# A change to a kernel

A Trainium2 kernel in raw Bass. Each change is traced through the code before it is run; then its result is given, and at the end why.

## The inputs

The reference program's inputs, by name, type and shape:

~~~text
L0_attn_x: float32 [8, 256, 128]
L0_attn_norm_w: float32 [128]
L0_attn_in_proj_w: float32 [772, 128]
L0_attn_conv_w: float32 [256, 4]
L0_attn_conv_b: float32 [256]
L0_attn_A_log: float32 [4]
L0_attn_D: float32 [4]
L0_attn_dt_bias: float32 [4]
L0_attn_out_proj_w: float32 [128, 256]
L0_ffn_norm_gamma: float32 [128]
L0_ffn_slot_norm_gamma: float32 [128]
L0_ffn_slot_embeds: float32 [8, 64, 128]
L0_ffn_w1: float32 [8, 128, 512]
L0_ffn_b1: float32 [8, 512]
L0_ffn_w2: float32 [8, 512, 128]
L0_ffn_b2: float32 [8, 128]
L0_c: float32 [8, 128]
L0_wmod: float32 [128, 768]
~~~

## The kernel

This version passes the check below. Parts that the changes do not touch are left out, as marked.

~~~python
import concourse.bass as bass
from concourse import mybir
from contextlib import ExitStack
def kernel_body(
    nc: bass.Bass,
    x: bass.AP,
    norm_w: bass.AP,
    in_proj_w: bass.AP,
    conv_w: bass.AP,
    conv_b: bass.AP,
    A_log: bass.AP,
    D: bass.AP,
# ... lines 13 to 24 left out
):
# ... lines 26 to 29 left out
    B, L, DM = x.shape
    H = A_log.shape[0]
    DI = out_proj_w.shape[1]
    HD = DI // H
    TAPS = conv_w.shape[1]
    E, S, _ = slot_embeds.shape
    HID = w1.shape[2]
    P = 128
    CT = DI // P
# ... lines 39 to 42 left out
    BP = 2
# ... lines 44 to 54 left out
    with ctx:
        def sb(name, shape, dt=fp32):
            return ctx.enter_context(nc.sbuf_tensor(name, shape, dt))
        per_pass = {}
        def sem(name, count=1):
            per_pass[name] = count
            return name, [ctx.enter_context(nc.semaphore(f"{name}_{j}")) for j in range(2)]
        def wait(eng, s, j, it, k=None):
            name, sems = s
            n = per_pass[name]
            eng.wait_ge(sems[j], it * n + (n if k is None else k))
# ... lines 66 to 69 left out
        ident = sb("ident", [P, P])
# ... lines 71 to 85 left out
        diag_d = spare[:, 0, :, :]
# ... lines 87 to 94 left out
        d_col = sb("d_col", [P, CT])
# ... lines 96 to 117 left out
        combT = sb("combT", [P, B, MT, L])
# ... lines 119 to 135 left out
        dv = two("dv", [P, 8, TP * H])
        Q = two("Q", [P, TP, P], bf16)
        ksm = two("ksm", [P, W], bf16)
        rsm = two("rsm", [P, H, W], bf16)
        gm = two("gm", [P, BP, 3, P])
        seg_e = two("seg_e", [P, 3, 512])
        seg_m = two("seg_m", [P, 3, 512])
# ... lines 143 to 148 left out
        lt_sb = [t[:, 0:NT, :] for t in seg_e]
        e_disp = [t[:, 0:NT, :] for t in seg_m]
# ... lines 151 to 154 left out
        s_c, s_vec, s_wmod, s_wmod_b, s_w, s_dt, s_wo, s_se, s_small = [
            ctx.enter_context(nc.semaphore(n))
# ... lines 157 to 160 left out
        s_act0 = ctx.enter_context(nc.semaphore("s_act0"))
# ... lines 162 to 186 left out
        ksm_done = sem("ksm_done")
        rsm_in = sem("rsm_in", 16)
        g_ps = sem("g_ps", 2)
        g_done = sem("g_done", 2)
        xht_ps = sem("xht_ps", 2)
        dtx_done = sem("dtx_done", 2)
        seg_ps = sem("seg_ps", 6)
        seg_done = sem("seg_done", 6)
        m_done = sem("m_done", 6)
        y_ps = sem("y_ps", 2)
        yg_done = sem("yg_done", 2)
        o_ps = sem("o_ps", 2)
        var2_done = sem("var2_done", 2)
        var_root_done = sem("var_root_done", 2)
        h2_done = sem("h2_done", 2)
        ms2_done = sem("ms2_done", 2)
        ms_root_done = sem("ms_root_done", 2)
# ... lines 204 to 226 left out
        eoT = seg_e[0][:, 0:2, :].rearrange("p a (b e s) -> p (a b) e s", e=2, s=S)
# ... lines 228 to 244 left out
        N_VEC, N_SMALL = 16 * 6, 16 * (3 + H)
        POOL_IDENT, POOL_IDENT_B, POOL_ALL = 2, 12, 16
        POOL_SE = POOL_ALL + 2
        PE_C, PE_MOD, PE_VEC, PE_W, PE_ROWS, PE_WO, PE_SE = 1, (2, 5), 3, 4, 6, 7, 8
        DVE_C, DVE_CS, DVE_VEC, DVE_G, DVE_ROWS, DVE_GATED = 1, 3, 4, 5, 7, 11
        ACT_TANH = 1
        ACT_WIN = ACT_TANH + 2
        ACT_SE = ACT_WIN + MT
        ACT_SE_UNIT = ACT_SE + 1
        ACT_WO = ACT_SE_UNIT + 1
        ACT_SN = ACT_WO + 1
        ACT_RSM = ACT_SN + 1
        def pipeline(eng, visits, once=()):
            todo = sorted([(p + UNIT_AT[j + 2 * it], n, j, it) for n, (p, _) in enumerate(visits)
                           for it in range(PASSES) for j in range(2)]
                          + [(p, n, None, None) for n, (p, _) in enumerate(once)])
            for _, n, j, it in todo:
                if j is None:
                    once[n][1]()
                    continue
                visits[n][1](j, it)
# ... lines 266 to 271 left out
        def _(sp):
# ... lines 273 to 283 left out
            sp.dma_start(dtb_row[:, :],
                         dt_bias.rearrange("(o h) -> o h", o=1).broadcast_to((P, H))).then_inc(s_small, 16)
            sp.dma_start(expA_row[:, :],
                         A_log.rearrange("(o h) -> o h", o=1).broadcast_to((P, H))).then_inc(s_small, 16)
            for h in range(H):
                sp.dma_start(d_col[(h % 2) * HD:(h % 2 + 1) * HD, h // 2:h // 2 + 1],
                             D[h:h + 1].rearrange("(o h) -> o h", o=1).broadcast_to((HD, 1))).then_inc(s_small, 16)
# ... lines 291 to 293 left out
            def load_mods(j, it):
                m0 = 2 if it == 0 else 0
                for bi in range(BP):
                    sp.dma_start(mods_bc[j][:, bi, m0:5, :].rearrange("p m d -> p (m d)"),
                                 mod_dram[bass.ds(it * 2 * BP + (j * BP + bi), 1), m0 * P:5 * P].broadcast_to((P, (5 - m0) * P))
# ... lines 299 to 314 left out
            def send_parts(j, it):
                wait(sp, ksm_done, j, it)
                if j == 1 and it == 0:
                    sp.wait_ge(s_act0, ACT_RSM)
                wait_before(sp, y_ps, j, it)
                sp.dma_start(rsm[j][0:3, :, :], ksm[j][PART_ROW:PART_ROW + 3 * H, :]).then_inc(rsm_in[1][j], 16)
# ... lines 321 to 342 left out
        def _(pool):
            nc.gpsimd.memset(ones_sq[:, :], 1.0).then_inc(s_pool, 1)
            pool.wait_ge(s_pool, 1)
            nc.gpsimd.affine_select(out=ident[:, :], in_=ones_sq[:, :], compare_op=ALU.is_equal, fill=0.0, base=0,
# ... lines 347 to 356 left out
            nc.gpsimd.tensor_copy(ident_b[:, :], ident[:, :]).then_inc(s_pool, 1)
            nc.gpsimd.tensor_single_scalar(neg_ident[:, :], ident[:, :], -SHIFT, ALU.mult).then_inc(s_pool, 1)
            nc.gpsimd.affine_select(out=future[:, :], in_=future[:, :], compare_op=ALU.is_ge, fill=-1e30, base=0,
                                    pattern=[[1, P]], channel_multiplier=-1).then_inc(s_pool, 1)
            nc.gpsimd.tensor_tensor(blk[:, 0, :], ident[:, PART_ROW:PART_ROW + H],
                                    ident[:, PART_ROW + H:PART_ROW + 2 * H], ALU.add).then_inc(s_pool, 1)
            pool.wait_ge(s_pool, 15)
            nc.gpsimd.tensor_tensor(blk[:, 1, :], blk[:, 0, :],
                                    ident[:, PART_ROW + 2 * H:PART_ROW + 3 * H], ALU.add).then_inc(s_pool, 1)
            def slot_roots():
                pool.wait_ge(s_act0, ACT_SE)
# ... lines 368 to 371 left out
                def visit(j, it):
                    wait(pool, done, j, it, k)
                    nc.gpsimd.tensor_scalar(root[j][:, tiles], src(j)[:, tiles],
                                            (LN_EPS, RMS_EPS, NORM_FLOOR ** 2 / DM)[kind], None,
                                            ALU.max if kind == 2 else ALU.add).then_inc(own[1][j], 1)
                    at = 2 if ready is root_done and kind == 1 else k
                    wait(pool, own, j, it, at)
                    nc.gpsimd.tensor_tensor(root[j][:, tiles], root[j][:, tiles], neg_half[:, tiles], ALU.pow
                                            ).then_inc(ready[1][j], 1)
                return visit
            def var_root(bi):
                return inverse_root(0, var2_done, pool_own_var, var_root_done, variances, bi + 1, of_batch(bi))
            def ms_root(bi):
                return inverse_root(2, ms2_done, pool_own_ms, ms_root_done, mean_squares, bi + 1, of_batch(bi))
            def add_basis(j, it):
                wait(pool, h_done, j, it)
                wait(pool, mods_in, j, it)
                for bi in range(BP):
                    t = slice(bi * NT, (bi + 1) * NT)
                    q = nc.gpsimd.tensor_tensor(basis[j][:, t, :], hh[j][:, t, :],
                                                mods_bc[j][:, bi, 2, :].unsqueeze(1).broadcast_to((P, NT, P)), ALU.mult)
# ... lines 393 to 397 left out
            mean_squares = lambda j: ms[j][:, :]
            def gate_weights(j, it):
                if it == 0:
                    pool.wait_ge(s_act0, ACT_WO)
                wait_before(pool, o_ps, j, it)
                for bi in range(BP):
                    q = nc.gpsimd.tensor_tensor(wo_gated[j][:, bi, :, :], woT[:, :, :],
                                                mods_bc[j][:, bi, 2, :].unsqueeze(1).broadcast_to((P, CT, P)), ALU.mult)
                q.then_inc(basis_done[1][j], 1)
            var_root1 = inverse_root(0, var_done, pool_own, root_done, variances, 1, slice(0, TP))
            ms_root1 = inverse_root(1, ms_done, pool_own, root_done, mean_squares, 1, slice(0, TP))
            visits = [(-23.59, var_root1), (-14.84, ms_root1), (-0.21, add_basis), (3.06, gate_weights),
                      (15.9, var_root(0)), (55.17, var_root(1)), (56.18, ms_root(0)), (56.2, ms_root(1))]
            pipeline(pool, visits, once=[(-12.0, slot_roots)])
            for j in range(2):
                wait(pool, slotsT_done, j, PASSES - 1)
            nc.gpsimd.memset(eo[:, :, :, P:P + 1], 1.0).then_inc(s_eo_ones, 1)
        @block.tensor
        def _(pe):
            def mm(o, lhsT, rhs, start=True, stop=True):
                return nc.tensor.matmul(o, lhsT, rhs, start=start, stop=stop)
            pe.wait_ge(s_pool, POOL_IDENT)
            pe.wait_ge(s_c, 16)
            nc.tensor.transpose(bank[0][:, P:P + B], c_nat[:, :], ident[0:B, 0:B]).then_inc(s_pe0, 1)
# ... lines 422 to 425 left out
            def first_mods(j):
                o = bank[5 + j][:, :].rearrange("p (b m d) -> p b m d", b=BP, m=2)
                for bi in range(BP):
                    b = j * BP + bi
                    nc.tensor.matmul(o[:, bi, :, :].rearrange("p m d -> p (m d)"), cs[:, b:b + 1].broadcast_to((P, P)),
                                     wmod_sb[:, 0:2 * P], start=bi == 0, stop=False, skip_group_check=True)
                nc.tensor.matmul(o[:, :, 1, :], one.broadcast_to((P, P)), one.unsqueeze(1).broadcast_to((P, BP, P)),
# ... lines 433 to 435 left out
            nc.tensor.transpose(bank[0][:, 0:VR], vec_nat[:, :], ident[0:VR, 0:VR]).then_inc(s_pe0, 1)
            pe.wait_ge(s_w, 16)
            for n in range(ROW_BLOCKS):
                q = nc.tensor.transpose(bank[1 + n // 4][:, tile_cols(n % 4)], w_nat[:, n, :], ident[:, :])
            pe.wait_ge(s_dt, 16)
            nc.tensor.transpose(bank[2][:, 2 * P:2 * P + H], dt_nat[:, :], ident[0:H, 0:H]).then_inc(s_pe0, 1)
# ... lines 442 to 444 left out
            mm(bank[7][0:B, P:2 * P], one.broadcast_to((P, B)), one.broadcast_to((P, P)), start=False)
            mm(bank[4][0:B, 0:3 * P], cs[:, :], wmod_sb[:, 3 * P:6 * P], stop=False)
            mm(bank[4][0:B, P:2 * P], one.broadcast_to((P, B)), one.broadcast_to((P, P)), start=False)
            mm(bank[7][:, 3 * P:3 * P + B], wmod_sb[:, tile_cols(5)], cs[:, :]).then_inc(s_pe0, 1)
            def t_wo():
                pe.wait_ge(s_dve0, DVE_ROWS)
                pe.wait_ge(s_wo, 16)
                for k in range(CT):
                    q = nc.tensor.transpose(bank[7][:, tile_cols(k)], wo_nat[:, tile_cols(k)], ident[:, :])
                q.then_inc(s_pe0, 1)
            def t_slot_embeds():
                pe.wait_ge(s_act0, ACT_SE_UNIT)
                for m in range(MT):
                    q = nc.tensor.transpose(bank[4][:, tile_cols(m)], se_nat[:, m, :], ident[:, :])
                q.then_inc(s_pe0, 1)
            pe.wait_ge(s_pool, POOL_ALL)
            def t_xn(j, it):
                wait(pe, xn_done, j, it)
                wait_before(pe, comb_done, j, it)
                if j == 1 and it == 0:
                    pe.wait_ge(s_act0, ACT_WO)
                for t in range(TP):
                    q = nc.tensor.transpose(bank[4 * j + 3][:, tile_cols(t)], xntok[j][:, t, 0:P], ident[:, :])
                q.then_inc(xnT_ps[1][j], 1)
            def t_xn2(bi):
                def visit(j, it):
                    wait(pe, xn2_done, j, it, bi + 1)
                    for n in range(NT):
                        q = nc.tensor.transpose(bank[4 * j + bi][:, L + n * P:L + (n + 1) * P],
                                                xn2tok[j][:, bi * NT + n, 0:P], ident[:, :])
                    q.then_inc(xn2T_ps[1][j], 1)
                return visit
            def project1(j, it):
                b0, b1, b2, b3 = bank[4 * j:4 * j + 4]
                wait(pe, xnT_done, j, it)
                if it == 0:
                    pe.wait_ge(s_act0, (ACT_WIN, ACT_SN)[j])
                for t in range(TP):
                    q = mm(b3[:, t * H:(t + 1) * H], xnT[j][:, tile_cols(t)], winT[:, DT0:ROWS])
# ... lines 484 to 497 left out
            def scores(j, it):
                wait(pe, xbc_done, j, it)
                for bi in range(BP):
                    wait(pe, conv_done, j, it, bi + 1)
                    o = bank[4 * j + bi]
                    t0 = bi * L
                    mm(o[:, 0:L], BT[j][:, t0:t0 + P], CTr[j][:, t0:t0 + L])
                    mm(o[:, L:L + P], BT[j][:, t0 + P:t0 + L], CTr[j][:, t0 + P:t0 + L]).then_inc(g_ps[1][j], 1)
            def running_sums(j, it):
# ... lines 507 to 509 left out
                mm(o[:, 0:TP * H], causal[:, :], dv[j][:, WD, :], stop=False)
                w4 = dv[j][:, WD, :].rearrange("p (b n h) -> p b n h", b=BP, n=NT)
                o4 = o[:, 0:TP * H].rearrange("p (b n h) -> p b n h", b=BP, n=NT)
# ... lines 513 to 519 left out
            def t_xh(j, it):
                for bi in range(BP):
                    wait(pe, g_done, j, it, bi + 1)
                    wait(pe, silu_done, j, it, 4)
                    for n in range(NT):
                        for k in range(CT):
                            t = bi * NT + n
                            q = nc.tensor.transpose(bank[4 * j + bi][:, tile_cols(n * CT + k)],
                                                    xhT[j][:, k, tile_cols(t)], ident[:, :])
                    q.then_inc(xht_ps[1][j], 1)
            def segment(f):
                def visit(j, it):
# ... lines 532 to 538 left out
                    if f >= 2:
                        wait(pe, seg_done, j, it, f - 1)
                    if g < 2:
                        mm(o[:, :], ksm[j][:, bi * L:bi * L + P],
                           rsm[j][:, 2 * g:2 * g + 2, bi * L:(bi + 1) * L], stop=False)
                        mm(o[:, :].rearrange("p (h t) -> p h t", h=2)[:, :, 0:P], ident_b[:, :],
                           future[:, :].unsqueeze(1).broadcast_to((P, 2, P)), start=False).then_inc(seg_ps[1][j], 1)
                    else:
                        mm(o[:, :], ksm[j][:, bi * L + P:bi * L + L],
                           rsm[j][:, :, bi * L + P:(bi + 1) * L], stop=False)
                        mm(o[:, :].rearrange("p (h t) -> p h t", h=H), ident_b[:, :],
                           future[:, :].unsqueeze(1).broadcast_to((P, H, P)), start=False).then_inc(seg_ps[1][j], 1)
                return visit
            def y_of(bi):
                def visit(j, it):
                    wait(pe, dtx_done, j, it, bi + 1)
                    for k in range(CT):
                        mm(bank[4 * j + bi][:, k * L:(k + 1) * L], diag_d[:, k, :], xhT[j][:, k, bi * L:(bi + 1) * L],
                           stop=False)
                        if k == 0:
                            wait(pe, m_done, j, it, 3 * bi + 3)
                        for h in (2 * k, 2 * k + 1):
                            o = bank[4 * j + bi][(h % 2) * HD:(h % 2 + 1) * HD, k * L:(k + 1) * L]
                            mm(o, dtx[j][:, bi * NT, h * HD:(h + 1) * HD],
                               seg_m[j][:, k, (h % 2) * L:(h % 2 + 1) * L], start=False, stop=False)
                            q = mm(o[:, P:L], dtx[j][:, bi * NT + 1, h * HD:(h + 1) * HD],
                                   seg_m[j][:, 2, tile_cols(h)], start=False)
                    q.then_inc(y_ps[1][j], 1)
                return visit
            def project_out(bi):
                def visit(j, it):
                    wait(pe, yg_done, j, it, bi + 1)
                    wait(pe, basis_done, j, it)
                    for n in range(NT):
                        t = bi * NT + n
                        for k in range(CT):
                            q = mm(bank[4 * j + bi][:, tile_cols(n)], xhT[j][:, k, tile_cols(t)], wo_gated[j][:, bi, k, :],
                                   start=k == 0, stop=k == CT - 1)
                    q.then_inc(o_ps[1][j], 1)
# ... lines 578 to 582 left out
            def logits(bi):
                def visit(j, it):
                    wait(pe, xn2T_done, j, it, bi + 1)
                    if bi:
                        wait(pe, comb_done, j, it, 2)
                    else:
                        wait(pe, seg_done, j, it)
                    for n in range(NT):
                        mm(by_token(j, bi, n)[:, :], xn2T[j][:, tile_cols(bi * NT + n)],
                           snT[:, :]).then_inc(lt_ps[1][j], 1)
                return visit
            def t_logits(bi):
                def visit(j, it):
                    if bi:
                        wait(pe, slotsT_done, j, it, bi)
                    else:
                        wait(pe, xn2T_done, j, it, 2)
                    wait(pe, lt_done, j, it, 2 * bi + 2)
                    for m in range(MT):
                        o = by_slot(j, bi, m // 2)
                        for n in range(NT):
                            at = (m % 2) * L + n * P
                            q = nc.tensor.matmul(o[:, at:at + P], lt_sb[j][:, n, tile_cols(m)], ident[:, :],
                                                 is_transpose=True, start=at == 0, stop=at == 512 - P,
                                                 skip_group_check=True)
                        if m % 2:
                            q.then_inc(ls_ps[1][j], 1)
                return visit
            def shifts(bi):
                def visit(j, it):
                    wait(pe, rshift_done, j, it, bi + 1)
                    wait(pe, cshift_done, j, it, bi + 1)
                    for n in range(NT):
                        for m in range(MT):
                            q = nc.tensor.matmul(by_token(j, bi, n)[:, tile_cols(m)],
                                                 cshift[j][:, m:m + 1].broadcast_to((P, P)), neg_ident[:, :],
                                                 start=False, stop=True, skip_group_check=True)
                        q.then_inc(shift_ps[1][j], 1)
                    for m2 in range(2):
                        for n in range(NT):
                            q = nc.tensor.matmul(by_slot(j, bi, m2)[:, :].rearrange("p (m t) -> p m t", m=2)[:, :, tile_cols(n)],
                                                 rshift[j][:, n:n + 1].broadcast_to((P, P)),
                                                 neg_ident[:, :].unsqueeze(1).broadcast_to((P, 2, P)),
                                                 start=False, stop=True, skip_group_check=True)
                        q.then_inc(shift_ps[1][j], 1)
                return visit
            def fill_slots(bi):
                def visit(j, it):
                    wait(pe, disp_done, j, it, 2 * bi + 2)
                    for m in range(MT):
                        o = by_token(j, bi, m // 2)[:, (m % 2) * (P + 1):(m % 2 + 1) * (P + 1)]
                        for n in range(NT):
                            q = mm(o, e_disp[j][:, n, tile_cols(m)], xn2tok[j][:, bi * NT + n, :],
                                   start=n == 0, stop=n == NT - 1)
                        if m % 2:
                            q.then_inc(slots_ps[1][j], 1)
                return visit
            def t_slots(bi):
                def visit(j, it):
                    wait(pe, slots_done, j, it, bi + 1)
                    wait(pe, comb_done, j, it, 2 * bi + 2)
                    for m in range(MT):
                        q = nc.tensor.transpose(bank[4 * j + 2][:, tile_cols(m)], slots[j][:, m, :], ident[:, :])
                    q.then_inc(slotsT_ps[1][j], 1)
                return visit
            visits = [(-11.85, t_xn), (-8.25, project1), (-5.29, project2), (4.92, project3), (7.52, scores),
# ... lines 649 to 678 left out
            def t_outputs(it):
# ... lines 680 to 683 left out
                for b in range(B):
                    q = nc.tensor.transpose(bank[6 + b // 4][:, tile_cols(b % 4)],
                                            eoT[:, b, :, :].rearrange("p e s -> p (e s)"), ident[:, :])
# ... lines 687 to 714 left out
        def _(act):
            A = nc.scalar.activation
# ... lines 717 to 719 left out
            A(cs_t[:, :], cT[:, :], ACT.Tanh, scale=0.5).then_inc(s_act0, 1)
# ... lines 721 to 731 left out
            def rsm_rows(j):
                act.wait_ge(s_pool, POOL_ALL)
                return A(rsm[j][:, :, :], blk[:, 1, :].unsqueeze(2).broadcast_to((P, H, W)), ACT.Copy)
            rsm_rows(0)
            def slot_squares():
                act.wait_ge(s_se, 16)
                for m in range(MT):
                    A(se_sq[:, :], se_nat[:, m, :], ACT.Square, scale=float(DM) ** -0.5,
                      accum_out=se_ss[:, m:m + 1]).then_inc(s_act0, 1)
                    act.wait_ge(s_act0, ACT_SE - MT + m + 1)
            def scale_win():
# ... lines 743 to 745 left out
                A(winT[:, 0:512], bank[1][:, :], ACT.Identity, scale=w).then_inc(s_act0, 1)
                A(winT[:, 512:ROWS], bank[2][:, 0:ROWS - 512], ACT.Identity, scale=w).then_inc(s_act0, 1)
            def unit_slots():
                act.wait_ge(s_pool, POOL_SE)
                for m in range(MT):
                    q = A(se_nat[:, m, :], se_nat[:, m, :], ACT.Identity, scale=se_r[:, m:m + 1])
                q.then_inc(s_act0, 1)
            def copy_wo():
                act.wait_ge(s_pe0, PE_WO)
                A(woT[:, :, :], bank[7][:, 0:CT * P].rearrange("p (k d) -> p k d", k=CT), ACT.Copy).then_inc(s_act0, 1)
            def copy_sn():
                act.wait_ge(s_dve0, DVE_G)
                act.wait_ge(s_pe0, PE_SE)
                A(snT[:, :], bank[4][:, :], ACT.Identity, scale=g_all[:, :]).then_inc(s_act0, 1)
            def small_rows():
                act.wait_ge(s_small, N_SMALL)
                A(expA_t[:, :], expA_row[:, :], ACT.Exp)
                for k in range(CT):
                    A(diag_d[:, k, :], ident[:, :], ACT.Identity, scale=d_col[:, k:k + 1])
            def mods(j, it, bi):
                return bass.ds(it * 2 * BP + j * BP + bi, 1)
            def squares(j, unused, tiles):
                for t in tiles:
                    q = A(unused[:, t, 0:P], hh[j][:, t, :], ACT.Square, scale=float(DM) ** -0.5,
                          accum_out=ms[j][:, t:t + 1])
                return q
            def mean_squares1(j, it):
                wait(act, h_done, j, it)
                squares(j, xntok[j], range(TP)).then_inc(ms_done[1][j], 1)
            def mean_squares2(bi):
                def visit(j, it):
                    wait(act, h2_done, j, it, bi + 1)
                    squares(j, xn2tok[j], range(bi * NT, (bi + 1) * NT)).then_inc(ms2_done[1][j], 1)
                return visit
            def copy_xnT(j, it):
                wait(act, xnT_ps, j, it)
                A(xnT[j][:, :], bank[4 * j + 3][:, :], ACT.Copy).then_inc(xnT_done[1][j], 1)
            def copy_xn2T(bi):
                def visit(j, it):
                    wait(act, xn2T_ps, j, it, bi + 1)
                    A(xn2T[j][:, bi * L:(bi + 1) * L], bank[4 * j + bi][:, L:2 * L], ACT.Copy
                      ).then_inc(xn2T_done[1][j], 1)
                return visit
            def first_tap(j, it):
                for k in range(CT):
                    wait(act, proj_ps, j, it, k + 2)
                    A(xcT[j][:, k, :], bank[4 * j + k][:, :], ACT.Identity, bias=vecT[:, RCB + k:RCB + k + 1],
                      scale=convw[:, k, TAPS - 1:TAPS]).then_inc(xbc_done[1][j], 1)
                wait(act, proj_ps, j, it, 4)
                A(BT[j][:, :], bank[4 * j + 2][:, :], ACT.Copy).then_inc(xbc_done[1][j], 1)
            def exp_dt(j, it):
                wait(act, nabs_done, j, it)
                A(dv[j][:, EDT, :], dv[j][:, NABS, :], ACT.Exp).then_inc(edt_done[1][j], 1)
            def copy_c(j, it):
                wait(act, proj_ps, j, it, 5)
                A(CTr[j][:, :], bank[4 * j + 3][:, :], ACT.Copy).then_inc(xbc_done[1][j], 1)
            def silu_z(k):
                def visit(j, it):
                    wait(act, z_ps, j, it, k + 1)
                    A(zsT[j][:, k, :], bank[4 * j + 2 + k][:, :], ACT.Silu).then_inc(silu_done[1][j], 1)
                return visit
            def silu_x(k):
                def visit(j, it):
                    wait(act, conv_done, j, it, k + 1)
                    A(xhT[j][:, k, :], xcT[j][:, k, :], ACT.Silu).then_inc(silu_done[1][j], 1)
                return visit
            def copy_scores(j, it):
                for bi in range(BP):
                    wait(act, g_ps, j, it, bi + 1)
                    A(gm[j][:, bi, :, :].rearrange("p n t -> p (n t)"), bank[4 * j + bi][:, 0:3 * P], ACT.Copy
                      ).then_inc(g_done[1][j], 1)
            def copy_parts(j, it):
                wait(act, parts_ps, j, it)
                A(ksm[j][:, :], bank[4 * j + 2][:, :].bitcast(bf16)[:, 0:W], ACT.Copy).then_inc(ksm_done[1][j], 1)
            def decay(f):
                def visit(j, it):
                    wait(act, seg_ps, j, it, f + 1)
                    if f >= 3:
                        wait(act, m_done, j, it, f - 2)
                    A(seg_e[j][:, f % 3, :], bank[4 * j + 2 + f % 2][:, :], ACT.Exp).then_inc(seg_done[1][j], 1)
                return visit
            def copy_logits(bi):
                def visit(j, it):
                    for n in range(NT):
                        wait(act, lt_ps, j, it, 2 * bi + n + 1)
                        A(lt_sb[j][:, n, :], bank[4 * j + (2, 0)[bi] + n][:, :], ACT.Copy).then_inc(lt_done[1][j], 1)
                return visit
            def exps(bi):
                def visit(j, it):
                    for n in range(NT):
                        wait(act, shift_ps, j, it, 4 * bi + n + 1)
                        A(e_disp[j][:, n, :], bank[4 * j + (2, 0)[bi] + n][:, :], ACT.Exp).then_inc(disp_done[1][j], 1)
                    for m2 in range(2):
                        wait(act, shift_ps, j, it, 4 * bi + NT + m2 + 1)
                        A(combT[:, mods(j, it, bi), 2 * m2:2 * m2 + 2, :].rearrange("p b m t -> p (b m t)"),
                          bank[4 * j + (0, 2)[bi] + m2][:, :], ACT.Exp).then_inc(comb_done[1][j], 1)
                return visit
            def copy_slotsT(bi):
                def visit(j, it):
                    wait(act, slotsT_ps, j, it, bi + 1)
                    A(slotsT[:, :, mods(j, it, bi), :].rearrange("p e b s -> p e (b s)"),
                      bank[4 * j + 2][:, :].rearrange("p (e s) -> p e s", e=E),
                      ACT.Identity, scale=vecT[:, RG:RG + 1]).then_inc(slotsT_done[1][j], 1)
                return visit
            visits = [(-22.63, mean_squares1), (-5.87, copy_xnT), (-2.21, exp_dt), (-2, first_tap),
# ... lines 851 to 856 left out
            pipeline(act, visits, once=[(-20.0, scale_win), (-19.5, slot_squares), (-7.2, unit_slots), (-7.0, small_rows), (-5.0, copy_wo),
                                        (-4.5, copy_sn), (-1.5, lambda: rsm_rows(1).then_inc(s_act0, 1))])
            def gelus(it):
                for j in range(2):
                    for k in range(HC):
                        wait(act, hid_ps, j, it, k + 1)
                        wait_before(act, eoT_ps, j, it)
                        A(act_h[j][k // 2][:, k % 2, :], bank[k][:, :], ACT.Gelu,
                          bias=vecT[:, bass.ds(it * 2 * HC + (RB1 + j * HC + k), 1)]).then_inc(gelu_done[1][j], 1)
            def copy_eo(it):
                for g in range(2):
                    act.wait_ge(eo_ps, it * 2 + (g + 1))
                    A(eo[:, 4 * g:4 * g + 4, bass.ds(it, 1), 0:P].rearrange("p b m d -> p b (m d)"),
# ... lines 870 to 876 left out
        def _(dve):
# ... lines 878 to 886 left out
            dve.wait_ge(s_act0, ACT_TANH)
            step0(V.scalar_tensor_tensor(cs[:, :], cs_t[:, :], 1.0, cT[:, :], ALU.add, ALU.mult))
            step0(V.tensor_scalar(cs[:, :], cs[:, :], 0.5, None, ALU.mult))
# ... lines 890 to 909 left out
            def statistics1(j, it):
                wait(dve, x_in, j, it)
                statistics_of(j, it, 0, range(TP), own_norm1, var_done)
            def statistics2(bi):
                def visit(j, it):
                    statistics_of(j, it, 1, range(bi * NT, (bi + 1) * NT), own_rest, var2_done)
                    wait(dve, var2_done, j, it, bi + 1)
                    wait(dve, mods_in, j, it)
                    centre(j, it, 1, [bi], own_rest)
                return visit
# ... lines 920 to 948 left out
            def centre(j, it, layer, batches, own):
                for bi in batches:
                    for t in range(bi * NT, (bi + 1) * NT):
                        q = V.scalar_tensor_tensor(hh[j][:, t, :], layer_input(layer, j, it, t), mv[j][:, t, 0:1],
                                                   mod_of(j, it, bi, 3 * layer + 1), ALU.subtract, ALU.mult)
                step(j, it, q, own)
            def modulation(j, it, layer, batches):
                for bi in batches:
                    for t in range(bi * NT, (bi + 1) * NT):
                        q = V.scalar_tensor_tensor(hh[j][:, t, :], hh[j][:, t, :], root[j][:, t:t + 1],
                                                   mod_of(j, it, bi, 3 * layer), ALU.mult, ALU.add)
                return q
            def centre1(j, it):
# ... lines 962 to 967 left out
            def modulate1(j, it):
                wait(dve, root_done, j, it, 1)
                modulation(j, it, 0, range(BP)).then_inc(h_done[1][j], 1)
            def modulate2(bi):
                def visit(j, it):
                    wait(dve, var_root_done, j, it, bi + 1)
                    modulation(j, it, 1, [bi]).then_inc(h2_done[1][j], 1)
                return visit
            def unit1(j, it):
                wait(dve, root_done, j, it, 2)
                for t in range(TP):
                    q = V.tensor_scalar(xntok[j][:, t, 0:P], hh[j][:, t, :], root[j][:, t:t + 1], None, ALU.mult)
                q.then_inc(xn_done[1][j], 1)
            def unit2(bi):
                def visit(j, it):
                    wait(dve, ms_root_done, j, it, bi + 1)
                    for t in range(bi * NT, (bi + 1) * NT):
                        q = V.tensor_scalar(xn2tok[j][:, t, 0:P], hh[j][:, t, :], root[j][:, t:t + 1], None, ALU.mult)
                    q.then_inc(xn2_done[1][j], 1)
                return visit
            def dt_in(j, it):
                wait(dve, proj_ps, j, it, 1)
                d = dv[j]
                step(j, it, V.tensor_tensor(d[:, VV, :].rearrange("p (t h) -> p t h", h=H),
                                            bank[4 * j + 3][:, 0:TP * H].rearrange("p (t h) -> p t h", h=H),
                                            dtb_row[:, :].unsqueeze(1).broadcast_to((P, TP, H)), ALU.add))
                V.scalar_tensor_tensor(d[:, NABS, :], d[:, VV, :], -1.0, d[:, VV, :], ALU.mult, ALU.min
                                       ).then_inc(nabs_done[1][j], 1)
            def softplus_steps(j, it):
# ... lines 997 to 1000 left out
                yield V.tensor_tensor(d[:, U, :], d[:, U, :], d[:, EDT, :], ALU.mult)
                yield V.tensor_tensor(d[:, U2, :], d[:, U, :], d[:, U, :], ALU.mult)
                yield V.tensor_scalar(d[:, PP, :], d[:, U2, :], ATANH_TERMS[0], None, ALU.mult)
                for term in ATANH_TERMS[1:]:
                    yield V.scalar_tensor_tensor(d[:, PP, :], d[:, PP, :], term, d[:, U2, :], ALU.add, ALU.mult)
                yield V.scalar_tensor_tensor(d[:, PP, :], d[:, PP, :], 1.0, d[:, U, :], ALU.add, ALU.mult)
                yield V.tensor_scalar(d[:, VV, :], d[:, VV, :], 0.0, None, ALU.max)
                yield V.scalar_tensor_tensor(d[:, DTH, :], d[:, PP, :], 2.0, d[:, VV, :], ALU.mult, ALU.add)
                V.scalar_tensor_tensor(d[:, WD, :].rearrange("p (t h) -> p t h", h=H),
                                       d[:, DTH, :].rearrange("p (t h) -> p t h", h=H), 1.0,
                                       expA_t[:, :].unsqueeze(1).broadcast_to((P, TP, H)), ALU.mult, ALU.mult
                                       ).then_inc(w_done[1][j], 1)
            def conv_steps(j, it):
                for k in range(CT):
                    wait(dve, xbc_done, j, it, k + 1)
                    acc = xcT[j][:, k, :].rearrange("p (b t) -> p b t", b=BP)
                    src = bank[4 * j + k][:, :].rearrange("p (b t) -> p b t", b=BP)
                    for back in range(1, TAPS):
                        q = V.scalar_tensor_tensor(acc[:, :, back:L], src[:, :, 0:L - back],
                                                   convw[:, k, TAPS - 1 - back:TAPS - back],
                                                   acc[:, :, back:L], ALU.mult, ALU.add)
# ... lines 1022 to 1025 left out
            def conv_and_softplus(j, it):
# ... lines 1027 to 1044 left out
            def parts(j, it):
                wait(dve, cum_ps, j, it)
                cum = bank[4 * j + 2][:, 0:TP * H].rearrange("p (t h) -> p t h", h=H)
                r = dv[j][:, PP, :].rearrange("p (t h) -> p t h", h=H)
                def part(i):
                    return Q[j][:, :, PART_ROW + i * H:PART_ROW + (i + 1) * H]
# ... lines 1051 to 1055 left out
            def dt_times_x(j, it):
                for bi in range(BP):
                    wait(dve, xht_ps, j, it, bi + 1)
                    V.tensor_tensor(
                        dtx[j][:, bi * NT:(bi + 1) * NT, :].rearrange("p t (h d) -> p (t h) d", h=H),
                        bank[4 * j + bi][:, :].rearrange("p (g d) -> p g d", d=HD),
                        dv[j][:, DTH, bi * NT * H:(bi + 1) * NT * H].unsqueeze(2).broadcast_to((P, NT * H, HD)),
                        ALU.mult).then_inc(dtx_done[1][j], 1)
            def weigh(f):
                def visit(j, it):
                    bi, g = divmod(f, 3)
                    wait(dve, seg_done, j, it, f + 1)
                    if f >= 3:
                        wait(dve, y_ps, j, it, 1)
                    if g < 2:
                        n, s = 2, gm[j][:, bi, 0:2, :].rearrange("p n t -> p (n t)")
                    else:
                        n, s = H, gm[j][:, bi, 2, :]
                    w = 512 // n
                    V.tensor_tensor(seg_m[j][:, g, :].rearrange("p (h t) -> p h t", h=n),
                                    seg_e[j][:, g, :].rearrange("p (h t) -> p h t", h=n),
                                    s.unsqueeze(1).broadcast_to((P, n, w)), ALU.mult).then_inc(m_done[1][j], 1)
                return visit
            def gate(bi):
                def visit(j, it):
                    wait(dve, y_ps, j, it, bi + 1)
                    v = (slice(None), slice(None), slice(bi * L, (bi + 1) * L))
                    V.tensor_tensor(xhT[j][v], bank[4 * j + bi][:, :].rearrange("p (k t) -> p k t", k=CT), zsT[j][v],
                                    ALU.mult).then_inc(yg_done[1][j], 1)
                return visit
            def x1(bi):
                def visit(j, it):
                    wait(dve, basis_done, j, it, 1)
                    wait(dve, o_ps, j, it, bi + 1)
                    step(j, it, V.tensor_tensor(x1_tile(j, it, bi * NT, NT),
                                                bank[4 * j + bi][:, 0:L].rearrange("p (t d) -> p t d", t=NT),
                                                basis[j][:, of_batch(bi), :], ALU.add))
                return visit
            def token_max(bi):
                def visit(j, it):
                    wait(dve, lt_done, j, it, 2 * bi + 2)
                    step(j, it, V.reduce_max(rmax[j][:, :], lt_sb[j][:, :, :], AX.X))
                    V.tensor_scalar(rshift[j][:, :], rmax[j][:, :], 1.0 / SHIFT, None, ALU.mult
                                    ).then_inc(rshift_done[1][j], 1)
                return visit
            def slot_max(bi):
                def visit(j, it):
                    for m2 in range(2):
                        wait(dve, ls_ps, j, it, 2 * bi + m2 + 1)
                        q = V.reduce_max(cmax[j][:, 2 * m2:2 * m2 + 2],
                                         bank[4 * j + (0, 2)[bi] + m2][:, :].rearrange("p (m t) -> p m t", m=2), AX.X)
                    step(j, it, q)
                    V.tensor_scalar(cshift[j][:, :], cmax[j][:, :], 1.0 / SHIFT, None, ALU.mult
                                    ).then_inc(cshift_done[1][j], 1)
                return visit
            def norm_slots(bi):
                def visit(j, it):
                    ps = [bank[4 * j + (2, 0)[bi] + m2][:, 0:2 * (P + 1)].rearrange("p (m d) -> p m d", m=2) for m2 in range(2)]
                    for m2 in range(2):
                        wait(dve, slots_ps, j, it, 2 * bi + m2 + 1)
                        q = V.reciprocal(rcs[j][:, 2 * m2:2 * m2 + 2], ps[m2][:, :, P])
                    step(j, it, q)
                    for m2 in range(2):
                        q = V.tensor_tensor(slots[j][:, 2 * m2:2 * m2 + 2, :], ps[m2][:, :, 0:P],
                                            rcs[j][:, 2 * m2:2 * m2 + 2].unsqueeze(2).broadcast_to((P, 2, P)), ALU.mult)
                    q.then_inc(slots_done[1][j], 1)
                return visit
            visits = [(-37.62, statistics1), (-35.75, centre1), (-34.13, modulate1), (-6.46, unit1),
                      (-1.93, dt_in), (0.56, conv_and_softplus), (21.7, parts),
                      (29.03, dt_times_x), (29.94, weigh(0)), (30.3, weigh(1)),
                      (32.61, weigh(2)), (36.36, gate(0)), (36.65, weigh(3)), (38.62, weigh(4)),
                      (38.64, weigh(5)), (38.86, x1(0)), (38.94, statistics2(0)), (42.02, modulate2(0)),
                      (42.71, gate(1)), (43.77, x1(1)), (43.79, statistics2(1)), (47.33, modulate2(1)),
                      (47.35, unit2(0)), (49.67, unit2(1)), (52.11, token_max(0)), (52.13, slot_max(0)),
                      (60.62, norm_slots(0)), (76.21, token_max(1)), (76.23, slot_max(1)),
                      (86.44, norm_slots(1))]
            pipeline(dve, visits, once=[(-31.6, vectors), (-6.0, rows_of_mods), (-2.1, gate_columns)])
            for it in range(E // 2):
                for j in range(2):
                    wait(dve, eoT_ps, j, it)
                    if it:
                        dve.wait_ge(eo_ps, it * 2)
                    V.scalar_tensor_tensor(eoT[:, :, j, :], bank[4 + j][:, :].rearrange("p (b s) -> p b s", b=B),
                                           vecT[:, bass.ds(it * 2 + (RB2 + j), 1)],
                                           gbT[:, :].unsqueeze(2).broadcast_to((P, B, S)), ALU.add, ALU.mult
                                           ).then_inc(eoT_done[1][j], 1)
            for it in range(B // 2):
                for j in range(2):
# ... lines 1144 to 1149 left out
                    for n in range(NT):
                        t = (it * 2 + j) * NT + n
                        q = V.scalar_tensor_tensor(x1tok[:, t, :], bank[2 * j + n][:, 0:P], rden[j][:, n:n + 1],
                                                   x1tok[:, t, :], ALU.mult, ALU.add)
# ... lines 1154 to 1173 left out
~~~

## The check

Each version is built for the chip and then run in the instruction-level simulator with its race detector on. The run must end, and the outputs must be finite and agree with the reference within bounds. A version can fail by a data race, a semaphore race, a deadlock, NaN or inf, wrong values, a read of memory that it has not written, or a refusal by the build. The simulator fills memory that was never written with NaN and refuses most reads of bytes that still belong to an earlier tile.

## Change 1, to the kernel above

~~~diff
--- before.py
+++ after.py
@@ -192,7 +192,8 @@
         dtx_done = sem("dtx_done", 2)
         seg_ps = sem("seg_ps", 6)
         seg_done = sem("seg_done", 6)
-        m_done = sem("m_done", 6)
+        m_done = sem("m_done", 4)
+        m_last_done = sem("m_last_done", 2)
         y_ps = sem("y_ps", 2)
         yg_done = sem("yg_done", 2)
         o_ps = sem("o_ps", 2)
@@ -404,10 +405,22 @@
                     q = nc.gpsimd.tensor_tensor(wo_gated[j][:, bi, :, :], woT[:, :, :],
                                                 mods_bc[j][:, bi, 2, :].unsqueeze(1).broadcast_to((P, CT, P)), ALU.mult)
                 q.then_inc(basis_done[1][j], 1)
+            def weigh_last(bi):
+                def visit(j, it):
+                    wait(pool, seg_done, j, it, 3 * bi + 3)
+                    wait(pool, g_done, j, it, bi + 1)
+                    if bi:
+                        wait(pool, y_ps, j, it, 1)
+                    nc.gpsimd.tensor_tensor(seg_m[j][:, 2, :].rearrange("p (h t) -> p h t", h=H),
+                                            seg_e[j][:, 2, :].rearrange("p (h t) -> p h t", h=H),
+                                            gm[j][:, bi, 2, :].unsqueeze(1).broadcast_to((P, H, P)),
+                                            ALU.mult).then_inc(m_last_done[1][j], 1)
+                return visit
             var_root1 = inverse_root(0, var_done, pool_own, root_done, variances, 1, slice(0, TP))
             ms_root1 = inverse_root(1, ms_done, pool_own, root_done, mean_squares, 1, slice(0, TP))
             visits = [(-23.59, var_root1), (-14.84, ms_root1), (-0.21, add_basis), (3.06, gate_weights),
-                      (15.9, var_root(0)), (55.17, var_root(1)), (56.18, ms_root(0)), (56.2, ms_root(1))]
+                      (15.9, var_root(0)), (55.17, var_root(1)), (56.18, ms_root(0)), (56.2, ms_root(1)),
+                      (32.61, weigh_last(0)), (38.64, weigh_last(1))]
             pipeline(pool, visits, once=[(-12.0, slot_roots)])
             for j in range(2):
                 wait(pool, slotsT_done, j, PASSES - 1)
@@ -556,7 +569,8 @@
                         mm(bank[4 * j + bi][:, k * L:(k + 1) * L], diag_d[:, k, :], xhT[j][:, k, bi * L:(bi + 1) * L],
                            stop=False)
                         if k == 0:
-                            wait(pe, m_done, j, it, 3 * bi + 3)
+                            wait(pe, m_done, j, it, 2 * bi + 2)
+                            wait(pe, m_last_done, j, it, bi + 1)
                         for h in (2 * k, 2 * k + 1):
                             o = bank[4 * j + bi][(h % 2) * HD:(h % 2 + 1) * HD, k * L:(k + 1) * L]
                             mm(o, dtx[j][:, bi * NT, h * HD:(h + 1) * HD],
@@ -820,7 +834,9 @@
             def decay(f):
                 def visit(j, it):
                     wait(act, seg_ps, j, it, f + 1)
-                    if f >= 3:
+                    if f == 5:
+                        wait(act, m_last_done, j, it, 1)
+                    elif f >= 3:
                         wait(act, m_done, j, it, f - 2)
                     A(seg_e[j][:, f % 3, :], bank[4 * j + 2 + f % 2][:, :], ACT.Exp).then_inc(seg_done[1][j], 1)
                 return visit
@@ -1067,14 +1083,10 @@
                     wait(dve, seg_done, j, it, f + 1)
                     if f >= 3:
                         wait(dve, y_ps, j, it, 1)
-                    if g < 2:
-                        n, s = 2, gm[j][:, bi, 0:2, :].rearrange("p n t -> p (n t)")
-                    else:
-                        n, s = H, gm[j][:, bi, 2, :]
-                    w = 512 // n
-                    V.tensor_tensor(seg_m[j][:, g, :].rearrange("p (h t) -> p h t", h=n),
-                                    seg_e[j][:, g, :].rearrange("p (h t) -> p h t", h=n),
-                                    s.unsqueeze(1).broadcast_to((P, n, w)), ALU.mult).then_inc(m_done[1][j], 1)
+                    V.tensor_tensor(seg_m[j][:, g, :].rearrange("p (h t) -> p h t", h=2),
+                                    seg_e[j][:, g, :].rearrange("p (h t) -> p h t", h=2),
+                                    gm[j][:, bi, 0:2, :].rearrange("p n t -> p (n t)").unsqueeze(1).broadcast_to((P, 2, L)),
+                                    ALU.mult).then_inc(m_done[1][j], 1)
                 return visit
             def gate(bi):
                 def visit(j, it):
@@ -1120,15 +1132,13 @@
                                             rcs[j][:, 2 * m2:2 * m2 + 2].unsqueeze(2).broadcast_to((P, 2, P)), ALU.mult)
                     q.then_inc(slots_done[1][j], 1)
                 return visit
-            visits = [(-37.62, statistics1), (-35.75, centre1), (-34.13, modulate1), (-6.46, unit1),
-                      (-1.93, dt_in), (0.56, conv_and_softplus), (21.7, parts),
-                      (29.03, dt_times_x), (29.94, weigh(0)), (30.3, weigh(1)),
-                      (32.61, weigh(2)), (36.36, gate(0)), (36.65, weigh(3)), (38.62, weigh(4)),
-                      (38.64, weigh(5)), (38.86, x1(0)), (38.94, statistics2(0)), (42.02, modulate2(0)),
-                      (42.71, gate(1)), (43.77, x1(1)), (43.79, statistics2(1)), (47.33, modulate2(1)),
-                      (47.35, unit2(0)), (49.67, unit2(1)), (52.11, token_max(0)), (52.13, slot_max(0)),
-                      (60.62, norm_slots(0)), (76.21, token_max(1)), (76.23, slot_max(1)),
-                      (86.44, norm_slots(1))]
+            visits = [(-37.62, statistics1), (-35.75, centre1), (-34.13, modulate1), (-6.46, unit1), (-1.93, dt_in),
+                      (0.56, conv_and_softplus), (21.7, parts), (29.03, dt_times_x), (29.94, weigh(0)),
+                      (30.3, weigh(1)), (36.36, gate(0)), (36.65, weigh(3)), (38.62, weigh(4)), (38.86, x1(0)),
+                      (38.94, statistics2(0)), (42.02, modulate2(0)), (42.71, gate(1)), (43.77, x1(1)),
+                      (43.79, statistics2(1)), (47.33, modulate2(1)), (47.35, unit2(0)), (49.67, unit2(1)),
+                      (52.11, token_max(0)), (52.13, slot_max(0)), (60.62, norm_slots(0)), (76.21, token_max(1)),
+                      (76.23, slot_max(1)), (86.44, norm_slots(1))]
             pipeline(dve, visits, once=[(-31.6, vectors), (-6.0, rows_of_mods), (-2.1, gate_columns)])
             for it in range(E // 2):
                 for j in range(2):
~~~

### Trace

1. The hunks in order.
 - Semaphore table: `m_done` goes from 6 to 4 increments per pass, and `m_last_done` (2 per pass, one semaphore per j) is new.
 - Pool: `weigh_last(bi)` is new. It reads `seg_e[j][:, 2]` and `gm[j][:, bi, 2]`, writes `seg_m[j][:, 2]`, waits on `seg_done`, `g_done` and, for bi = 1, `y_ps`, and increments `m_last_done`. Its visits are placed at 32.61 and 38.64.
 - PE `y_of`: the wait `m_done` 3·bi+3 becomes `m_done` 2·bi+2 plus `m_last_done` bi+1.
 - ACT `decay`: f = 5 waits on `m_last_done` 1; f = 3 and 4 keep `m_done` f−2.
 - DVE `weigh`: the g = 2 branch is removed.
 - DVE visit list: `weigh(2)` and `weigh(5)` are removed, and the other positions are unchanged.

2. Counts on `m_done`. The remaining visits are `weigh(0)`, `weigh(1)`, `weigh(3)`, `weigh(4)`, each with one increment, so 4 per pass. The helper computes `it * n + k` with n = 4. For it = 0, `y_of(0)` waits for 2 (f = 0, 1) and `y_of(1)` for 4 (f = 3, 4). For it = 1 the values are 6 and 8. All increments come from DVE in one order, so the values match the events meant.

3. Counts on `m_last_done`. `weigh_last(0)` and `weigh_last(1)` give 1 and 2 in pass 0, then 3 and 4 in pass 1. `y_of(bi)` waits for it·2+bi+1, which agrees.

4. Is `seg_e` slot reuse still covered? `decay(3)` rewrites slot 0 and waits for `m_done` 1, which is `weigh(0)`. `decay(4)` rewrites slot 1 and waits for 2, which is `weigh(1)`. `decay(5)` rewrites slot 2 and waits for `m_last_done` it·2+1, which is `weigh_last(0)`. Each reader is covered by the right increment.

5. Is `seg_m` slot 2 protected? The PE reads it in `y_of(0)` through `seg_m[j][:, 2, tile_cols(h)]`, and `q.then_inc(y_ps[1][j], 1)` follows the last matmul. Matmuls complete in program order. `weigh_last(1)` has `if bi: wait(pool, y_ps, j, it, 1)`, so the rewrite comes after those reads. Across passes, `weigh_last(0)` of pass 1 waits for `seg_done` 9. Whether the ACT and PE chain behind it covers `y_of(1)` of pass 0 depends partly on the omitted head of `segment`; the chain through the same banks makes it plausible, and it is left open.

6. Are the Pool operands legal? `seg_e`, `seg_m` and `gm` all come from `two(...)`, and the SBUF helper names them as [P, ...] tiles; `lt_sb` and `e_disp` alias only slots 0 to NT−1 of them. With H = 4 and P = 128, `seg_e[j][:, 2, :]` is 512 columns viewed as (4, 128), and the `gm` operand is [P, 128] broadcast to (P, 4, 128). No PSUM operand appears, which matters because the GPSIMD engine cannot touch PSUM. Shapes agree.

7. Who writes `gm[j][:, bi, 2]`? `copy_scores` on ACT does, incrementing `g_done` once per bi. `weigh_last` waits for `g_done` bi+1, so the data is there. `seg_e` slot 2 is written by `decay(2)` or `decay(5)`, the third and sixth `seg_done` increments, and `3 * bi + 3` gives 3 and 6.

8. DVE `weigh`, g < 2: the old width was 512 // 2 = 256, and the new operand is broadcast to (P, 2, L). With L = 256 (two P blocks, as `BT[j][:, t0 + P:t0 + L]` shows) the shape is the same. Arithmetic is unchanged.

9. The neighbours of the new instructions on Pool. `pipeline` sorts by `(p + UNIT_AT[j + 2 * it], n, j, it)`; the place in the `visits` list matters only on ties. For one unit (j, it) the offset is the same for every visit, so the order within a unit is by p, whatever the omitted `UNIT_AT` holds: `var_root1` −23.59, `ms_root1` −14.84, `add_basis` −0.21, `gate_weights` 3.06, `var_root(0)` 15.9, `weigh_last(0)` 32.61, `weigh_last(1)` 38.64, `var_root(1)` 55.17, `ms_root(0)` 56.18, `ms_root(1)` 56.2. Thus `var_root(0)` stands ahead of `weigh_last(0)` on the same in-order queue. Can `var_root(0)` finish without it?

10. What `var_root(0)` needs. It is `inverse_root(0, var2_done, ..., bi + 1, ...)`, and the visit begins with `wait(pool, done, j, it, k)`: for unit (0, 0), `var2_done[0] >= 1`. `var2_done` is handed to `statistics_of` only in `statistics2(bi)`; `statistics1` passes `var_done`. The body of `statistics_of` is omitted, but it runs only when a DVE visit calls it, and `statistics2(0)` sits at 38.94.

11. What DVE does before 38.94 in the same unit. The order is `weigh(1)` 30.3, `gate(0)` 36.36, `weigh(3)` 36.65, `weigh(4)` 38.62, `x1(0)` 38.86, `statistics2(0)` 38.94. `gate(0)` begins with `wait(dve, y_ps, j, it, bi + 1)`, for unit (0, 0) `y_ps[0] >= 1`. `weigh(3)` waits for the same value. DVE cannot go past `gate(0)` until `y_of(0)` has finished.

12. What `y_of(0)` needs. After the first diagonal matmul, at k = 0, the PE executes `wait(pe, m_last_done, j, it, bi + 1)`, so `m_last_done[0] >= 1`. The increment `q.then_inc(y_ps[1][j], 1)` stands after that wait. The only instruction that increments `m_last_done` is the Pool multiply in `weigh_last`. For unit (0, 0) the first such multiply is the visit at 32.61.

13. Closing the loop. Pool at 15.9 waits for `var2_done[0]` 1; that needs DVE past `gate(0)`; that needs `y_ps[0]` 1; that needs PE past `m_last_done[0]` 1; that needs Pool at 32.61, which stands after the first wait in Pool's own stream. Could another unit supply the value? Each j has its own semaphore, `sems[j]`, and for j = 0 unit (0, 0) is the first user. Pass 1's `weigh_last(0)` for j = 0 would have to be sorted ahead of pass 0's `var_root(0)`, and even then its `seg_done` wait would be for 9, beyond what pass 0 can give while it is stuck. No other path exists.

14. Why the position 15.9 was harmless earlier: before the change Pool had nothing between 15.9 and 55.17 that the path to `y_ps` needed, so it could sit blocked there. The new visits break exactly that property. The later ones are placed consistently: `var_root(1)` at 55.17 comes after `weigh_last(1)`.

15. Weighing. Operands, counts and slot reuse hold in the printed lines. The queue order on Pool closes a wait cycle of Pool, PE and DVE in the first unit, on every schedule, since it rests on in-order queues and one sort key. Nothing before that point looks racy, and no output can be produced. The open cross-pass question of step 5 is never reached. Forecast: the run stalls with Pool at `var2_done`, PE at `m_last_done` and DVE at `y_ps`.

Verdict before the run: it deadlocks (chance of passing: 3 in 100).

### Result

The version deadlocked.

~~~text
DeadlockException: Deadlock detected!
simulate(): machine quiescent with 46 timeline(s) still parked — deadlock:
  core 0 I-1524: parked on SemWait { wait: SyncWait { sync_type: semaphore, id: 173, ant_name: Some("seg_ps_1"), wait_mode: sem_ge_imm, wait_value: Some(3), wait_reg: None }, receive_overhead_ns: 8 }
  core 0 I-202: parked on SemWait { wait: SyncWait { sync_type: semaphore, id: 186, ant_name: Some("var2_done_0"), wait_mode: sem_ge_imm, wait_value: Some(1), wait_reg: None }, receive_overhead_ns: 35 }
  core 0 I-2112: parked on SemWait { wait: SyncWait { sync_type: semaphore, id: 180, ant_name: Some("y_ps_0"), wait_mode: sem_ge_imm, wait_value: Some(1), wait_reg: None }, receive_overhead_ns: 7 }
  core 0 I-492: parked on SemWait { wait: SyncWait { sync_type: semaphore, id: 178, ant_name: Some("m_last_done_0"), wait_mode: sem_ge_imm, wait_value: Some(1), wait_reg: None }, receive_overhead_ns: 29 }
[cut]
~~~

## Trying a fix

Steps 9 to 13 already name this fault. The message matches: Pool parks on `var2_done_0` at 1, PE on `m_last_done_0` at 1, DVE on `y_ps_0` at 1. ACT's `seg_ps_1` at 3 is `decay(2)` of j = 1, starved behind them. The list is cut after four lines.

~~~diff
--- before.py
+++ after.py
@@ -420,5 +420,5 @@
             ms_root1 = inverse_root(1, ms_done, pool_own, root_done, mean_squares, 1, slice(0, TP))
             visits = [(-23.59, var_root1), (-14.84, ms_root1), (-0.21, add_basis), (3.06, gate_weights),
-                      (15.9, var_root(0)), (55.17, var_root(1)), (56.18, ms_root(0)), (56.2, ms_root(1)),
+                      (38.96, var_root(0)), (55.17, var_root(1)), (56.18, ms_root(0)), (56.2, ms_root(1)),
                       (32.61, weigh_last(0)), (38.64, weigh_last(1))]
             pipeline(pool, visits, once=[(-12.0, slot_roots)])
~~~

At 38.96 `var_root(0)` follows both `weigh_last` visits of its unit and DVE's `statistics2(0)` key, and precedes `modulate2(0)` at 42.02, so the Pool, PE and DVE cycle opens. Counts on each semaphore stay as they are. The remaining risk is across units: `var_root(1)` at 55.17 may stand behind the other j's `weigh_last`, which is harmful only for some values of the omitted `UNIT_AT`. The ACT wait suggests that the two units lie close together, so a pass is likely. Chance of passing: 80 in 100.

The patched version passed the check.

The run confirms that Pool's order at 38.96 opens the cycle, in the simulator only, as the patched version was not run on a chip. The patch cures the fault and keeps the third multiply on Pool. It gives up the early slot of `var_root(0)`, which now waits behind both `weigh_last` visits, though only `weigh_last(0)` stood in the cycle. `var_root(1)` stays at 55.17. The forecast's remark that the two units lie close together guesses at the left-out `UNIT_AT`.

## Why change 1 failed

The deciding rule, from the code and the message: an engine's stream does not pass an unmet wait, and `pipeline` sorts that stream by key, not by place in the list. Before the change the third multiply stood on DVE ahead of `gate(0)`. A chip would hang too; the Trainium skill's page on debugging hangs names an unsatisfiable set of semaphore waits as a usual cause.

The trace in hindsight. Step 9 decided it, by sorting Pool's visits on their positions; steps 10 to 13 hold and closed the cycle. Recounted: `m_done` waits 2, 4, then 6, 8; `m_last_done` 1, 2, then 3, 4; the pass 1 `seg_done` wait 6 + 3 = 9; width 512 / 4 = 128. Step 5 rested on the left-out head of `segment` and left the reuse of `seg_m` slot 2 across passes open. The failing run stopped in pass 0 and could not settle it. The patched version keeps `weigh_last` and ran through both passes with the race detector on and no race reported, so the chain that step 5 called plausible stood in that run. Step 10 leaned on the left-out body of `statistics_of`, which the printed `var2_done_0` wait supports.

To carry over. When work moves to another engine's in-order stream, place it by the sort key and list every wait ahead of it there. For each such wait, check that its producer does not itself depend on the moved work.
